# A change to a kernel

A Trainium2 kernel in raw Bass. Each change is traced through the code before it is run; then its result is given, and at the end why.

## The inputs

From the reference program:

~~~python
kernel_name = 'mk_decoder_preln_d2_seqx_r8_ce5e76'
~~~

The reference program's inputs, by name, type and shape:

~~~text
x: float32 [4, 256, 256]
ctx_512: float32 [4, 256, 64]
L0_attn_w_project: float32 [768, 256]
L0_attn_w_out: float32 [256, 256]
L0_xattn_W_k: float32 [64, 64]
L0_xattn_b_k: float32 [64]
L0_xattn_ln_gamma: float32 [256]
L0_xattn_ln_beta: float32 [256]
L0_ffn_w1: float32 [1024, 256]
L0_ffn_w2: float32 [1024, 256]
L0_ffn_w3: float32 [256, 1024]
L1_attn_Wq: float32 [256, 256]
L1_attn_Wk: float32 [256, 64]
L1_attn_Wv: float32 [256, 64]
L1_attn_Wproj: float32 [256, 256]
L1_xattn_Wq: float32 [2048, 256]
L1_xattn_w_kc_q: float32 [16, 128, 192]
L1_xattn_w_kc_kv: float32 [16, 128, 64]
L1_xattn_W_qr: float32 [16, 192, 64]
L1_xattn_W_kr: float32 [16, 64, 64]
L1_xattn_Wo: float32 [256, 2048]
L1_ffn_gate_w: float32 [32, 256]
L1_ffn_gate_bias: float32 [32]
L1_ffn_w1: float32 [32, 256, 128]
L1_ffn_w2: float32 [32, 128, 256]
L1_ffn_w3: float32 [32, 256, 128]
L1_ffn_shared_gate: float32 [256, 256]
L1_ffn_shared_up: float32 [256, 256]
L1_ffn_shared_down: float32 [256, 256]
~~~

## The kernel

This version passes the check below. Parts that the changes do not touch are left out, as marked.

~~~python
from contextlib import ExitStack
import concourse.bass as bass
from concourse import mybir
F32 = mybir.dt.float32
BF16 = mybir.dt.bfloat16
F32R = mybir.dt.float32r
U32 = mybir.dt.uint32
ALU = mybir.AluOpType
ACT = mybir.ActivationFunctionType
AX = mybir.AxisListType
P = 128
D = 256
NB = 4
SEQ = 256
KD = D // P
NT = NB * SEQ // P
NH = 16
HD = D // NH
PAIRS = NH // 2
FF = 1024
GRP = 64
QB = 127.0
ROUND = 12582912.0
# ... lines 24 to 26 left out
NE = 32
# ... lines 28 to 33 left out
EC = 8
NC = NE // EC
SLOTS = EC * CAP
KS = SLOTS // P
STAGES = 6
class Steps:
    def __init__(self, eng, sem):
        self.eng, self.sem, self.done, self.shift = eng, sem, 0, 0
    def mark(self, ins):
        ins.then_inc(self.sem, 1)
        self.done += 1
    def wait(self):
        self.eng.wait_ge(self.sem, self.shift + self.done)
    def wait_apart(self, scrap):
        self.wait()
        self.eng.memset(scrap, 0.0)
    def loop(self, i, first, per):
        self.shift, self.done, self.first, self.per = i * per + first, 0, first, per
    def end(self, count, name):
        assert self.done == self.per, (name, "increments in an iteration:", self.done)
        self.shift, self.done = 0, self.first + count * self.per
# ... lines 55 to 62 left out
def build(nc, a, out):
    ctx = ExitStack()
    with ctx:
        def sb(name, shape, dt=F32):
            return ctx.enter_context(nc.sbuf_tensor(name, shape, dt))
        def sem(name):
            return ctx.enter_context(nc.semaphore(name))
        room = (nc.sbuf_base + 31) // 32 * 32
        sb("shared_room", [P, 4096 + 8])
        def at(name, shape, start, dt=F32):
            return nc.alloc_sbuf_tensor_at(name, shape, dt, offset=room + start)
        bank = ctx.enter_context(nc.psum_tensor("bank", [P, 8, 512], F32))
        X = sb("X", [P, NT, D])
        ident = sb("ident", [P, P])
# ... lines 77 to 85 left out
        stat = sb("stat", [P, 2, 6])
        mv = sb("mv", [P, 2, 2])
        veps = sb("veps", [P, 2])
        rstd = sb("rstd", [P, 2])
        xns = sb("xns", [P, 2, 2, D])
        xn = xns[:, 0]
        xnTs = sb("xnTs", [P, 2, KD, SEQ])
        xnT = xnTs[:, 0]
# ... lines 94 to 128 left out
        early_at = (nc.sbuf_base + 31) // 32 * 32 - room
        early = at("early", [P, 2 * EC * 768], early_at)
        sb("early_room", [P, 2 * EC * 768 + 8])
# ... lines 132 to 140 stand in the diff
        hot = [at(f"hot{i}", [P, NT, SLOTS], early_at + i * NT * SLOTS * 4, F32R) for i in range(2)]
        hotT = at("hotT", [P, NT, KS, P], early_at + 2 * NT * SLOTS * 4, F32R)
        xm = early[:, 8192:8192 + NT * D].rearrange("p (t n) -> p t n", t=NT)
        wabs = sb("wabs", [P, 3])
        wmean = sb("wmean", [P, 3])
# ... lines 146 to 152 stand in the diff
        raw_at = (nc.sbuf_base + 31) // 32 * 32 - room
        raw = at("raw", [P, 16384], raw_at)
        sb("raw_room", [P, 16384 + 8])
# ... lines 156 to 178 left out
        XN = [at(f"XN{i}", [P, NT, D], raw_at + (12288 + i * NT * D) * 4, F32R) for i in range(2)]
# ... lines 180 to 194 left out
        before = later[:, 0:128]
# ... lines 196 to 219 left out
        keep = work[:, 4304:4560].rearrange("p (t e) -> p t e", t=NT)
# ... lines 221 to 226 left out
        s_wff = sem("s_wff")
# ... lines 228 to 234 left out
        mv_ready = sem("mv_ready")
        veps_ready = sem("veps_ready")
        rstd_ready = sem("rstd_ready")
        xn_ready = sem("xn_ready")
        xnTp_ready = sem("xnTp_ready")
        xnT_ready = sem("xnT_ready")
        x_done = sem("x_done")
        dve_steps = [sem(f"dve_steps{p}") for p in range(6)]
# ... lines 243 to 260 left out
        y_ready = sem("y_ready")
# ... lines 262 to 274 left out
        x_half = sem("x_half")
        sexp_ready = sem("sexp_ready")
        wabs_ready = sem("wabs_ready")
# ... lines 278 to 283 stand in the diff
        hq_ready = sem("hq_ready")
        hT_psum = sem("hT_psum")
        hT_ready = sem("hT_ready")
# ... lines 287 to 334 left out
        hot_ready = sem("hot_ready")
# ... lines 336 to 347 left out
        def _(sp):
            def load(dst, src, s):
                sp.dma_start(dst, src).then_inc(s, 16)
# ... lines 351 to 353 left out
            load(causal[:], a["causal"], s_const)
            load(head_rows[:], a["head_rows"], s_const)
            load(wo0, a["w_o0"].rearrange("(k p) n -> p k n", p=P), s_w0)
            load(ctxT[:], a["ctxT"].rearrange("d (b s) -> d b s", b=NB), s_ctx)
            load(ctxk[:], a["ctx"].rearrange("(t p) d -> p t d", p=P), s_ctx)
            load(wk[:], a["w_k"], s_ctx)
            load(bk_col[:], a["b_k"].rearrange("(d o) -> d o", o=1), s_ctx)
# ... lines 361 to 368 stand in the diff
            load(cos1[:], a["cos1"].rearrange("(r p) n -> p r n", p=P), s_w1)
            load(sin1[:], a["sin1"].rearrange("(r p) n -> p r n", p=P), s_w1)
            load(wq_x, a["w_xq"].rearrange("(h p) n -> p h n", p=P), s_wx)
            load(wcq, a["w_cq"].rearrange("(h p) n -> p h n", p=P), s_wx)
            load(wckv, a["w_ckv"].rearrange("(h p) n -> p h n", p=P), s_wx)
            load(wo_x, a["w_xo"].rearrange("(h p) n -> p h n", p=P), s_wx)
            load(wqr, a["w_qr"].rearrange("r (h n) -> r h n", h=NH), s_wx)
# ... lines 376 to 397 left out
            sp.wait_ge(x_done, NB * STAGES + (NC * NT // 2 if STAGES > 5 else 0))
            sp.dma_start(out.rearrange("(t p) d -> p t d", p=P), X[:]).then_inc(s_out, 16)
            sp.wait_ge(s_out, 16)
        @block.gpsimd
        def _(pool):
# ... lines 403 to 409 left out
            def rstd_of(n, eps, mv_s, veps_s, rstd_s):
                pool.wait_ge(mv_s, 2 * (n + 1))
                pool.tensor_tensor(veps[:], mv[:, :, 1], epsilons[:, 0:2] if eps == 1e-5 else epsilons[:, 2:4],
                                   ALU.add).then_inc(veps_s, 1)
                pool.wait_ge(veps_s, n + 1)
                pool.tensor_tensor(rstd[:], veps[:], halfneg[:], ALU.pow).then_inc(rstd_s, 1)
            def norm(n):
                rstd_of(n, 1e-5, mv_ready, veps_ready, rstd_ready)
            def attention(l):
                for u, b, j in slots():
                    v = u + 2
                    if 0 <= v < UNITS:
# ... lines 422 to 426 left out
                        for e in range(2):
                            pool.tensor_tensor(kM[:, v % 2, e, :], kT[:, (v // PAIRS) % 2, g, :],
                                               head_rows[:, 2 * pj + e:2 * pj + e + 1].to_broadcast([P, SEQ]),
                                               ALU.mult).then_inc(kM_ready[l], 1)
                    if j == 5 and b + 2 < NB:
                        norm(b + 2 + 3 * NB * l)
            pool.wait_ge(s_const, 3 * 16)
            attention(0)
            if STAGES > 1:
                pool.wait_ge(s_ctx, 7 * 16)
                with pool.Fori(0, NB) as b:
                    pool.tensor_copy(ctb[:].unsqueeze(1), ctxT[:, bass.ts(b, 1), :]).then_inc(ctb_ready, 1)
# ... lines 439 to 446 stand in the diff
                norm(4 * NB)
                for u, b, h in cross_slots():
                    v = u + 1
                    if 0 <= v < CROSS:
# ... lines 451 to 453 left out
                        for f in range(2):
                            pool.tensor_tensor(qx_r[:, v % 2, f], qx_c[:, v % 2, f], qx_s[:, v % 2, 1 - f],
                                               ALU.add).then_inc(qx_ready, 1)
                    if h == 4 and 0 <= b < NB - 1:
                        norm(4 * NB + b + 1)
            if STAGES > 5:
                pool.wait_ge(mmv_ready, NT)
                pool.tensor_tensor(mveps[:], mmv[:, :, 1], many_halves[:, 1], ALU.add).then_inc(mveps_ready, 1)
                pool.wait_ge(mveps_ready, 1)
                pool.tensor_tensor(mrstd[:], mveps[:], many_halves[:, 0], ALU.pow).then_inc(mrstd_ready, 1)
                for b in range(NB):
# ... lines 465 to 467 left out
                    pool.tensor_tensor(XN[1][:, ts, :], xm[:, ts, :], XN[0][:, ts, :].bitcast(F32),
                                       ALU.subtract).then_inc(XN_trail, 1)
        @block.scalar
        def _(act):
            act.preload_act_table(ACT.Exp)
            def copy_xnT(n):
                act.wait_ge(xnTp_ready, n + 1)
                act.activation(xnT[:], bank[:, 7, :].rearrange("p (k n) -> p k n", k=KD), ACT.Copy).then_inc(xnT_ready, 1)
            def attention(l):
# ... lines 477 to 491 left out
                for u, b, j in slots():
                    if 0 <= u + 1 < UNITS:
                        exps(u + 1)
                    if 0 <= u < UNITS:
                        act.wait_ge(pT_psum[l], u + 1)
                        if u >= 2:
                            act.wait_ge(av_done[l], u - 1)
                        act.activation(probT[:, u % 2, 4:6, :], bank[:, 5, 0:256].rearrange("p (m n) -> p m n", m=2),
                                       ACT.Copy).then_inc(pT5_ready[l], 1)
# ... lines 501 to 507 stand in the diff
                        if j == (4 if l else 2):
                            act.wait_ge(proj[l], (4 * n + 4) if l else (3 * n + 2))
                            act.activation(kT[:, i], shared, ACT.Copy).then_inc(k_ready[l], 1)
                        if l == 0 and j == 3:
                            act.wait_ge(proj[l], 3 * n + 3)
                            act.activation(V[:, i], shared, ACT.Copy).then_inc(v_ready[l], 1)
                    if 0 <= b - 1 < NB and j == 5:
                        act.wait_ge(oT_psum[l], b)
                        act.activation(OT[:], shared, ACT.Copy).then_inc(oT_ready[l], 1)
            attention(0)
            if STAGES > 1:
                with act.Fori(0, NB) as b:
# ... lines 520 to 523 left out
                    act.activation(outT[:], bank[0:DC, 2, 0:SEQ], ACT.Copy, scale=float(D) ** -0.5).then_inc(outT_ready, 1)
                    act.wait_ge(smax_ready, b + 1)
                    for r in range(2):
                        act.activation(prob_x[:, r, :], simg[:, r, :], ACT.Exp, bias=nmax[:, 0, r:r + 1],
                                       accum_out=sums[:, r, 0:1]).then_inc(sexp_ready, 1)
# ... lines 529 to 550 stand in the diff
            if STAGES > 4:
                for h in range(NH):
                    act.wait_ge(fold_psum, h + 1)
                    act.activation(Aq[:, h], bank[:, h % 2, 0:2 * CQ].rearrange("p (k n) -> p k n", k=KD),
                                   ACT.Copy).then_inc(fold_act, 1)
                for g in range(NH // 4):
                    act.wait_ge(fold_psum, NH + g + 1)
                    act.activation(Gq[:, 8 * g:8 * g + 8], bank[0:HC, g % 2, :].rearrange("p (m n) -> p m n", m=8).unsqueeze(
                        2).to_broadcast([HC, 8, 2, DC]), ACT.Copy).then_inc(fold_act, 1)
                for g in range(PAIRS // 2):
                    act.wait_ge(fold_psum, NH + NH // 4 + g + 1)
                    act.activation(Cx[:, 2 * g:2 * g + 2], bank[:, g % 2, :].rearrange("p (j n) -> p j n", j=2),
# ... lines 563 to 569 stand in the diff
                        j = w // 2
                        act.wait_ge(cT_psum, j + 1)
                        act.activation(cT[:, j % 2], bank[:, 2, 256:512], ACT.Copy).then_inc(cT_ready, 1)
# ... lines 573 to 581 left out
                    if 0 <= u < CROSS:
# ... lines 583 to 585 left out
                        act.activation(zz[:, u % 2], bank[:, 2, 0:SEQ], ACT.Copy).then_inc(z_ready, 1)
                    if 0 <= w < CROSS:
                        act.wait_ge(pxT_psum, w + 1)
                        if w >= 2:
# ... lines 590 to 596 stand in the diff
                for b in range(NB):
                    ts = slice(2 * b, 2 * b + 2)
                    act.wait_ge(xmT_psum, b + 1)
                    act.activation(xmT[:, b], bank[:, 6 + b % 2, :].rearrange("p (k n) -> p k n", k=KD), ACT.Copy).then_inc(xmT_ready, 1)
                    act.activation(XN[0][:, ts, :], xm[:, ts, :], ACT.Copy).then_inc(XN_lead, 1)
# ... lines 602 to 604 left out
                for b in range(NB):
# ... lines 606 to 608 left out
                    act.activation(sh_g[:, b % 2], bank[:, 1 + 2 * (b % 2), :].rearrange("p (f n) -> p f n", f=2), ACT.Silu).then_inc(shg_ready, 1)
                act.wait_ge(gat_psum, 1)
                act.activation(bufT, bank[:, 0:2, :], ACT.Copy).then_inc(buf_ready, 1)
                for c in range(NC):
                    act.wait_ge(eh_psum, c + 1)
                    act.activation(h_g, bank[:, 4, :], ACT.Silu).then_inc(eg_ready, 1)
                    for t in range(0, NT, 2):
                        act.wait_ge(hotT_psum, NT * c + t + 1)
                        act.activation(hotT[:, t], bank[:, 2, :].rearrange("p (k n) -> p k n", k=KS), ACT.Copy).then_inc(hotT_even, 1)
# ... lines 618 to 622 left out
                    if c + 1 < NC:
                        act.wait_ge(gat_psum, c + 2)
                        act.activation(bufT, bank[:, 0:2, :], ACT.Copy).then_inc(buf_ready, 1)
        @block.vector
        def _(dve):
            dve.wait_ge(s_const, 3 * 16)
            dve.tensor_copy(ident_h[:], ident[:]).then_inc(casts, 1)
            dve.tensor_copy(causal_h[:], causal[:]).then_inc(casts, 1)
            dve.wait_ge(s_x, 16)
            def norm(n, b, st):
                for r in range(2):
                    st.mark(dve.bn_stats(stat[:, r, :], X[:, bass.ts(b, 2), :][:, r, :]))
                st.wait_apart(scrap[:])
                for r in range(2):
                    dve.bn_aggr(mv[:, r, :], stat[:, r, :]).then_inc(mv_ready, 1)
                dve.wait_ge(mv_ready, 2 * n + 2)
                dve.wait_ge(rstd_ready, n + 1)
                for r in range(2):
                    dve.tensor_scalar(xn[:, r, :], X[:, bass.ts(b, 2), :][:, r, :], mv[:, r, 0:1], rstd[:, r:r + 1],
                                      ALU.subtract, ALU.mult).then_inc(xn_ready, 1)
            def add_y(n, b, col, scale=None):
                dve.wait_ge(y_ready, n + 1)
                xb = X[:, bass.ts(b, 2), :]
                y = col.rearrange("p (r n) -> p r n", r=2)
                if scale is None:
                    dve.tensor_tensor(xb, y, xb, ALU.add).then_inc(x_done, 1)
                else:
                    dve.scalar_tensor_tensor(xb, y, scale, xb, ALU.mult, ALU.add).then_inc(x_done, 1)
            def attention(l, st):
# ... lines 652 to 672 left out
                def rope(n, r):
                    dve.wait_ge(proj[1], 4 * n + r + 1)
                    src = bank[:, 7, 0:320].rearrange("p (h n) -> p h n", n=HD)
# ... lines 676 to 720 left out
            if STAGES > 1:
                st = Steps(dve, dve_steps[1])
                with dve.Fori(0, NB) as b:
                    st.loop(b, 0, 7)
                    dve.wait_ge(x_done, b + 1)
                    norm(b + NB, b, st)
                    dve.wait_ge(kv_psum, b + 1)
                    dve.tensor_tensor(kvj[:], bank[:, 1, 0:2 * DC].rearrange("p (r n) -> p r n", r=2),
                                      bk_row[:].unsqueeze(1).to_broadcast([P, 2, DC]), ALU.add).then_inc(kvj_ready, 1)
# ... lines 730 to 733 left out
                    for r in range(2):
                        dve.bn_aggr(mv[:, r, :], stat[:, r, :]).then_inc(smv_ready, 1)
# ... lines 736 to 740 left out
                    st.wait()
                    st.mark(dve.tensor_tensor(simg, simn, gamma[:].unsqueeze(1).to_broadcast([P, 2, D]), ALU.mult))
                    st.wait()
                    dve.tensor_tensor(simg, simg, beta[:].unsqueeze(1).to_broadcast([P, 2, D]), ALU.add).then_inc(smax_pre, 1)
                    dve.wait_ge(smax_pre, b + 1)
                    dve.tensor_reduce(nmax[:, 0, 0:2], simg, AX.X, ALU.max, negate=True).then_inc(smax_ready, 1)
                    dve.wait_ge(sexp_ready, 2 * b + 2)
                    dve.reciprocal(rsum[:, :, 0], sums[:, :, 0]).then_inc(srcp_ready, 1)
                    dve.wait_ge(srcp_ready, b + 1)
                    for r in range(2):
                        xb = X[:, bass.ts(b, 2), :][:, r, :]
                        o = dve.scalar_tensor_tensor(xb, prob_x[:, r, :], rsum[:, r, 0:1], xb, ALU.mult, ALU.add)
                        if r:
                            o.then_inc(x_done, 1)
                        else:
                            o.then_inc(x_half, 1)
                st.end(NB, "cross attention 0")
            if STAGES > 2:
                dve.wait_ge(s_wff, 3 * 16)
# ... lines 760 to 813 stand in the diff
                attention(1, Steps(dve, dve_steps[3]))
            if STAGES > 4:
                dve.wait_ge(s_wx, 10 * 16)
                st = Steps(dve, dve_steps[4])
                src = ctxk[:].rearrange("p (b r) n -> p b r n", b=NB)
                dve.tensor_tensor(kv_c, src, cosk[:].unsqueeze(1).to_broadcast([P, NB, 2, DC]), ALU.mult).then_inc(kv_parts, 1)
                for f in range(2):
                    o = DC // 2 * f
                    dve.tensor_tensor(kv_s[:, :, :, o:o + 32], src[:, :, :, 32 - o:64 - o],
                                      sink[:, :, o:o + 32].unsqueeze(1).to_broadcast([P, NB, 2, 32]), ALU.mult).then_inc(kv_parts, 1)
                dve.wait_ge(kv_parts, 3)
                for e in range(2):
                    dve.tensor_tensor(kvr[:, :, e, :], kv_c.rearrange("p b r n -> p (b r) n"),
                                      kv_s.rearrange("p b r n -> p (b r) n"), ALU.add).then_inc(kvr_ready, 1)
                def cross_stats(b):
                    for r in range(2):
                        st.mark(dve.bn_stats(stat[:, r, :], X[:, 2 * b + r, :]))
                    st.wait()
                    for r in range(2):
                        dve.bn_aggr(mv[:, r, :], stat[:, r, :]).then_inc(mv_ready, 1)
                def cross_apply(b):
                    dve.wait_ge(mv_ready, 2 * (4 * NB + b) + 2)
                    dve.wait_ge(rstd_ready, 4 * NB + b + 1)
                    for r in range(2):
                        dve.tensor_scalar(xns[:, b % 2, r, :], X[:, 2 * b + r, :], mv[:, r, 0:1], rstd[:, r:r + 1],
                                          ALU.subtract, ALU.mult).then_inc(xn_ready, 1)
                def expert_stats(tiles):
                    dve.wait_ge(x_done, 4 * NB + tiles[-1] // 2 + 1)
                    for t in tiles:
                        st.mark(dve.bn_stats(mstat[:, t, :], X[:, t, :]))
                    st.wait()
                    for t in tiles:
                        dve.bn_aggr(mmv[:, t, :], mstat[:, t, :]).then_inc(mmv_ready, 1)
                dve.wait_ge(x_done, 4 * NB)
# ... lines 848 to 852 left out
                for u, b, h in cross_slots():
# ... lines 854 to 889 left out
                    if b >= 1 and h == 3:
                        dve.wait_ge(y_ready, 3 * NB + b)
                        xb = X[:, 2 * b - 2:2 * b, :]
                        dve.tensor_tensor(xb, bank[:, 7, :].rearrange("p (r n) -> p r n", r=2), xb, ALU.add).then_inc(x_done, 1)
            if STAGES > 5:
# ... lines 895 to 902 left out
                def step(ins):
                    st.mark(ins)
                    st.wait()
# ... lines 906 to 984 left out
                for c in range(NC):
# ... lines 986 to 1008 left out
                    for q in range(NT // 2):
# ... lines 1010 to 1014 left out
                        xb = X[:, 2 * q:2 * q + 2, :]
# ... lines 1016 to 1019 left out
        def _(pe):
            mm, tr = pe.matmul, pe.transpose
            pe.wait_ge(s_const, 3 * 16)
            pe.wait_ge(casts, 2)
            def turn_xn(n, ready=None, count=None, then=None):
                pe.wait_ge(xn_ready if ready is None else ready, 2 * n + 2 if ready is None else count)
                for k in range(KD):
                    for r in range(2):
                        o = tr(bank[:, 7, k * SEQ + r * P:k * SEQ + (r + 1) * P], xn[:, r, k * P:(k + 1) * P], ident[:])
                o.then_inc(xnTp_ready, 1)
                if then:
                    then()
                pe.wait_ge(xnT_ready, n + 1)
            def attention(l):
                def score(u):
# ... lines 1035 to 1041 left out
                    for r in range(2):
# ... lines 1043 to 1046 left out
                        mm(view[:, :, n - P:n], ident_h[:], causal_h[:].unsqueeze(1).to_broadcast([P, 2, P]),
                           start=False, stop=True, skip_group_check=True).then_inc(s_ready[l], 1)
# ... lines 1049 to 1075 left out
                def turned(src, done):
                    for k in range(KD):
                        for r in range(2):
                            o = tr(bank[:, 7, k * SEQ + r * P:k * SEQ + (r + 1) * P], src[:, r, k * P:(k + 1) * P], ident[:])
                    o.then_inc(done, 1)
                def front(n, j):
                    if j == 0:
                        pe.wait_ge(xn_ready, 2 * (n + 3 * NB * l) + 2)
                        if n >= 3:
# ... lines 1085 to 1091 stand in the diff
                        m = j - 1
                        for g in range(2):
                            for k in range(KD):
                                o = mm(bank[:, 7, g * SEQ:(g + 1) * SEQ], wqkv0[:, k, m * D + g * P:m * D + (g + 1) * P],
                                       xnT[:, k, :], start=(k == 0), stop=(k == KD - 1), skip_group_check=True)
# ... lines 1097 to 1119 left out
                def back(n, j):
# ... lines 1121 to 1125 left out
                    if j == 6:
# ... lines 1127 to 1132 left out
                        o.then_inc(y_ready, 1)
# ... lines 1134 to 1146 left out
            if STAGES > 1:
                pe.wait_ge(s_ctx, 7 * 16)
                with pe.Fori(0, NB) as b:
                    pe.wait_ge(ctb_ready, b + 1)
                    for r in range(2):
                        mm(bank[:, 1, r * DC:(r + 1) * DC], ctb[:, r * P:(r + 1) * P], wk[:], start=True, stop=True,
                           skip_group_check=True)
                    mm(bank[0:DC, 0, 0:SEQ], wk[:], ctb[:], start=True, stop=True).then_inc(kv_psum, 1)
# ... lines 1155 to 1161 left out
                    for r in range(2):
                        o = mm(bank[:, 3, r * SEQ:(r + 1) * SEQ], outT[:, r * P:(r + 1) * P], kvT[:], start=True, stop=True,
                               skip_group_check=True)
                    o.then_inc(sim_ready, 1)
            if STAGES > 2:
                pe.wait_ge(setup, 6)
# ... lines 1168 to 1198 stand in the diff
            if STAGES > 4:
                pe.wait_ge(s_wx, 10 * 16)
                for h in range(NH):
# ... lines 1202 to 1214 left out
                for g in range(PAIRS // 2):
                    pe.wait_ge(fold_act, NH + NH // 4 + g - 1)
                    for m in range(4):
                        h, j = 4 * g + m, m // 2
                        o = mm(bank[DC * (m % 2):DC * (m % 2 + 1), g % 2, j * D:(j + 1) * D], wckv[:, h, :], wo_x[:, h, :],
                               start=True, stop=True, skip_group_check=True)
                    o.then_inc(fold_psum, 1)
                pe.wait_ge(fold_act, NH + NH // 4 + PAIRS // 2)
                pe.wait_ge(kvr_ready, 2)
# ... lines 1224 to 1230 stand in the diff
                        bv, hv = v // NH, v % NH
# ... lines 1232 to 1238 stand in the diff
                                       xnTs[:, bv % 2, k, :], start=(k == 0), stop=(k == KD - 1), skip_group_check=True)
                        o.then_inc(qx_psum, 1)
                    if 0 <= u < CROSS:
# ... lines 1242 to 1311 left out
            if STAGES > 5:
# ... lines 1313 to 1342 left out
                def shared_out(b):
                    pe.wait_ge(shh_ready, b + 1)
                    if b >= 2:
                        pe.wait_ge(x_done, 5 * NB + b - 1)
# ... lines 1347 to 1363 left out
                pe.wait_ge(mask_ready, 1)
                mm(bank[:, 4, 0:NT * NE], before, mask.rearrange("p t e -> p (t e)"), start=True, stop=False)
                mm(bank[:, 4, 0:NT * NE], ones[:], seen.rearrange("p t e -> p (t e)"), start=False,
# ... lines 1367 to 1389 stand in the diff
                    if c > 0:
                        pe.wait_ge(hotT_even, NT // 2 * c)
                    for t in range(NT):
                        for part in range(2):
                            o = mm(bank[0:NE, 2, :], wgts[part][:, t, :], hot[i][:, t, :],
                                   start=(t == 0 and part == 0), stop=(t == NT - 1 and part == 1))
# ... lines 1396 to 1412 left out
                    for t in range(NT):
# ... lines 1414 to 1416 left out
                            pe.wait_ge(hotT_even, NT // 2 * c + t // 2)
                        elif t >= 3:
                            pe.wait_ge(hotT_odd, NT // 2 * c + t // 2)
# ... lines 1420 to 1427 stand in the diff
                        s, half = e // 2, CAP * (e % 2)
                        o = mm(bank[half:half + CAP, 6 + s // 2, (s % 2) * D:(s % 2 + 1) * D], h_T[:, e * CAP:(e + 1) * CAP],
# ... lines 1430 to 1436 stand in the diff
                    for q in range(NT // 2):
                        n = c * (NT // 2) + q
                        if q >= 2:
                            pe.wait_ge(x_done, 6 * NB + n - 1)
# ... lines 1441 to 1507 left out
~~~

## The check

Each version is built for the chip and then run in the instruction-level simulator with its race detector on. The run must end, and the outputs must be finite and agree with the reference within bounds. A version can fail by a data race, a semaphore race, a deadlock, NaN or inf, wrong values, a read of memory that it has not written, or a refusal by the build. The simulator fills memory that was never written with NaN and refuses most reads of bytes that still belong to an earlier tile. The race detector takes semaphore waits and drains, with what follows from them, as order. Queue order serves between TensorE's matmuls and transposes, except in the row-tile case below; on another engine it does not order a compute instruction's write after an earlier compute instruction's read, whatever the distance. It also counts as data races, when nothing orders them, two engines on one PSUM bank and 32-partition quadrant, reads included; two matmuls from different row tiles of one tiling mode into one bank and quadrant; and two Pool instructions in which different Q7 cores both read or both write the same 16 partitions, the cores being counted from each operand's start partition. A wait on an engine's compute instruction covers its earlier compute instructions. Most reads of SBUF or PSUM bytes last written under another tensor's name are refused, padding included.

## Change 1, to the kernel above

~~~diff
--- before.py
+++ after.py
@@ -132,9 +132,10 @@
         wqkv0 = early[:, 0:1536].rearrange("p (k n) -> p k n", k=KD)
         wo0 = early[:, 1536:2048].rearrange("p (k n) -> p k n", k=KD)
         w_ff = early[:, 2048:2048 + 6144]
-        s1 = w_ff[:, 0:2048].rearrange("p (k n) -> p k n", k=KD)
-        s2 = w_ff[:, 2048:4096].rearrange("p (k n) -> p k n", k=KD)
+        w_in = [w_ff[:, 2048 * i:2048 * (i + 1)].rearrange("p (k n) -> p k n", k=KD) for i in range(2)]
+        s_in = [at(f"s_in{i}", [P, KD, FF], early_at + (2048 + 2048 * i) * 4, F32R) for i in range(2)]
         s3 = w_ff[:, 4096:6144].rearrange("p (k n) -> p k n", k=FF // P)
+        xqT = at("xqT", [P, 2, 2, KD, SEQ], early_at + 8192 * 4, F32R)
         Aq = early[:, 0:6144].rearrange("p (h k n) -> p h k n", h=NH, k=KD)
         Gq = early[0:HC, 6144:10240].rearrange("p (m e n) -> p m e n", m=2 * NH, e=2)
         Cx = early[:, 10240:12288].rearrange("p (j n) -> p j n", j=PAIRS)
@@ -146,7 +147,7 @@
         gmax = sb("gmax", [P, 2, 16])
         grcp = sb("grcp", [P, 2, 16])
         gscl = sb("gscl", [P, 2, 16])
-        xq = xn
+        gscl_h = sb("gscl_h", [P, 2, 16])
         gate_f = work[:, 0:2048].rearrange("p (r n) -> p r n", r=2)
         hid = work[:, 2048:4096].rearrange("p (r n) -> p r n", r=2)
         hidT = work[:, 4096:6144].rearrange("p (r m n) -> p r m n", r=2, m=8)
@@ -278,6 +279,10 @@
         wmean_psum = sem("wmean_psum")
         sign_ready = sem("sign_ready")
         xq_ready = sem("xq_ready")
+        xqT_psum = sem("xqT_psum")
+        xqT_lead = sem("xqT_lead")
+        xqT_ready = sem("xqT_ready")
+        hq_rounded = sem("hq_rounded")
         hid_psum = sem("hid_psum")
         gate_ready = sem("gate_ready")
         hid_used = sem("hid_used")
@@ -361,8 +366,8 @@
             load(bk_row[:], a["b_k"].rearrange("(o d) -> o d", o=1).to_broadcast([P, DC]), s_ctx)
             load(gamma[:], a["gamma"].rearrange("(o d) -> o d", o=1).to_broadcast([P, D]), s_ctx)
             load(beta[:], a["beta"].rearrange("(o d) -> o d", o=1).to_broadcast([P, D]), s_ctx)
-            load(s1, a["w_f1"].rearrange("(k p) n -> p k n", p=P), s_wff)
-            load(s2, a["w_f2"].rearrange("(k p) n -> p k n", p=P), s_wff)
+            load(w_in[0], a["w_f1"].rearrange("(k p) n -> p k n", p=P), s_wff)
+            load(w_in[1], a["w_f2"].rearrange("(k p) n -> p k n", p=P), s_wff)
             load(s3, a["w_f3"].rearrange("(k p) n -> p k n", p=P), s_wff)
             load(wqkv1[:], a["w_qkv1"].rearrange("(k p) n -> p k n", p=P), s_w1)
             load(wo1[:], a["w_o1"].rearrange("(k p) n -> p k n", p=P), s_w1)
@@ -439,8 +444,15 @@
                     norm(b + NB)
                     rstd_of(b, 1e-6, smv_ready, sveps_ready, srstd_ready)
             if STAGES > 2:
-                with pool.Fori(0, NB) as b:
-                    norm(b + 2 * NB)
+                norm(2 * NB)
+                for t in range(-1, NT):
+                    if t % 2 == 1 and (t + 1) // 2 + 1 < NB:
+                        norm(2 * NB + (t + 1) // 2 + 1)
+                    if t >= 0:
+                        pool.wait_ge(hq_rounded, t + 1)
+                        hg = hid[:, t % 2, :].rearrange("p (g n) -> p g n", n=GRP)
+                        pool.tensor_tensor(hg, hg, gscl_h[:, t % 2, :].unsqueeze(2).to_broadcast([P, 16, GRP]),
+                                           ALU.mult).then_inc(hq_ready, 1)
             if STAGES > 3:
                 attention(1)
             if STAGES > 4:
@@ -501,7 +513,7 @@
                     n, i = b + 1, (b + 1) % 2
                     if 0 <= n < NB:
                         if j == 0:
-                            copy_xnT(n + 3 * NB * l)
+                            copy_xnT(n + 2 * NB * l)
                         if j == (3 if l else 1):
                             act.wait_ge(proj[l], (4 * n + 3) if l else (3 * n + 1))
                             act.activation(qT[:, i], shared, ACT.Copy, scale=float(HD) ** -0.5).then_inc(q_ready[l], 1)
@@ -529,22 +541,31 @@
             if STAGES > 2:
                 act.preload_act_table(ACT.Silu)
                 act.wait_ge(wabs_ready, 3)
-                for w in (s1, s2, s3):
-                    act.activation(w, w, ACT.Sign).then_inc(sign_ready, 1)
+                for w, signs in ((w_in[0], s_in[0][:]), (w_in[1], s_in[1][:]), (s3, s3)):
+                    act.activation(signs, w, ACT.Sign).then_inc(sign_ready, 1)
                 act.wait_ge(wmean_psum, 1)
                 act.activation(wmean[:], bank[:, 6, 0:3], ACT.Copy, scale=1.0 / (D * FF)).then_inc(sign_ready, 1)
                 act.wait_ge(sign_ready, 4)
-                with act.Fori(0, NB) as b:
-                    copy_xnT(b + 2 * NB)
-                    for r in range(2):
+                def lead_xqT(b):
+                    act.wait_ge(xqT_psum, b + 1)
+                    if b >= 2:
+                        act.wait_ge(hid_psum, 2 * (2 * b - 2))
+                    act.activation(xqT[:, b % 2, 0], bank[:, 7, :].rearrange("p (k n) -> p k n", k=KD), ACT.Copy).then_inc(xqT_lead, 1)
+                lead_xqT(0)
+                for t in range(-1, NT):
+                    if t + 1 < NT:
                         for c in range(2):
-                            act.wait_ge(hid_psum, b * 4 + (2 * r + c + 1))
-                            act.activation(gate_f[:, r, c * 512:(c + 1) * 512], bank[:, 2 * c, :], ACT.Silu,
+                            act.wait_ge(hid_psum, 2 * (t + 1) + c + 1)
+                            if t >= 1:
+                                act.wait_ge(hid_used, 2 * (t - 1) + c + 1)
+                            act.activation(gate_f[:, (t + 1) % 2, c * 512:(c + 1) * 512], bank[:, 2 * c, :], ACT.Silu,
                                            scale=wmean[:, 0:1]).then_inc(gate_ready, 1)
-                    for r in range(2):
-                        act.wait_ge(hT_psum, b * 2 + (r + 1))
-                        act.activation(hidT[:, r], bank[:, 4:6, :].rearrange("p a (m n) -> p (a m) n", m=4),
+                    if t >= 0:
+                        act.wait_ge(hT_psum, t + 1)
+                        act.activation(hidT[:, t % 2], bank[:, 4:6, :].rearrange("p a (m n) -> p (a m) n", m=4),
                                        ACT.Copy).then_inc(hT_ready, 1)
+                    if t >= 0 and t % 2 == 0 and t // 2 + 1 < NB:
+                        lead_xqT(t // 2 + 1)
             if STAGES > 3:
                 act.preload_act_table(ACT.Exp)
                 attention(1)
@@ -563,7 +584,7 @@
                                    ACT.Copy).then_inc(fold_act, 1)
                 act.wait_ge(kvrT_psum, 1)
                 act.activation(kk[:, :, 0, :], bank[:, 5:7, :].rearrange("p a (b n) -> p (a b) n", b=2), ACT.Copy).then_inc(kk_lead, 1)
-                copy_xnT(4 * NB)
+                copy_xnT(3 * NB)
                 for u, b, h in cross_slots():
                     w = u - 4
                     if w >= 0 and w % 2 == 1:
@@ -590,7 +611,7 @@
                             act.wait_ge(cx_psum, w - 1)
                         act.activation(pxT[:, w % 2], bank[:, 5, :].rearrange("p (k n) -> p k n", k=2), ACT.Copy).then_inc(pxT_ready, 1)
                     if h == 8 and 0 <= b < NB - 1:
-                        act.wait_ge(xnTp_ready, 4 * NB + b + 2)
+                        act.wait_ge(xnTp_ready, 3 * NB + b + 2)
                         act.activation(xnTs[:, (b + 1) % 2], bank[:, u % 2, :].rearrange("p (k n) -> p k n", k=KD),
                                        ACT.Copy).then_inc(xnT_ready, 1)
             if STAGES > 5:
@@ -760,54 +781,79 @@
                 for n in range(3):
                     dve.tensor_reduce(wabs[:, n:n + 1], w_ff[:, 2048 * n:2048 * (n + 1)], AX.X, ALU.add,
                                       apply_absolute_value=True).then_inc(wabs_ready, 1)
-                def scales(m, k):
-                    st.mark(dve.tensor_scalar_max(gscl[:, m, 0:k], gmax[:, m, 0:k], 1e-5))
+                st = Steps(dve, dve_steps[2])
+                def step(ins):
+                    st.mark(ins)
                     st.wait()
-                    st.mark(dve.reciprocal(grcp[:, m, 0:k], gscl[:, m, 0:k]))
+                def scales(m, k, keep):
+                    step(dve.tensor_scalar_max(gscl[:, m, 0:k], gmax[:, m, 0:k], 1e-5))
+                    step(dve.reciprocal(grcp[:, m, 0:k], gscl[:, m, 0:k]))
+                    st.mark(dve.tensor_scalar_mul(grcp[:, m, 0:k], grcp[:, m, 0:k], QB))
+                    step(dve.tensor_scalar_mul(keep, gscl[:, m, 0:k], 1.0 / QB))
+                def ffn_stats(b):
+                    dve.wait_ge(x_done, NB + b + 1)
+                    for r in range(2):
+                        st.mark(dve.bn_stats(stat[:, r, :], X[:, 2 * b + r, :]))
                     st.wait()
-                    st.mark(dve.tensor_scalar_mul(grcp[:, m, 0:k], grcp[:, m, 0:k], QB))
-                    st.mark(dve.tensor_scalar_mul(gscl[:, m, 0:k], gscl[:, m, 0:k], 1.0 / QB))
-                    st.wait()
-                st = Steps(dve, dve_steps[2])
-                with dve.Fori(0, NB) as b:
-                    st.loop(b, 0, 23)
-                    dve.wait_ge(x_done, b + (NB + 1))
-                    norm(b + 2 * NB, b, st)
-                    dve.wait_ge(xn_ready, b * 2 + (4 * NB + 2))
-                    xg = xn[:].rearrange("p r (g n) -> p (r g) n", n=GRP)
-                    st.mark(dve.tensor_reduce(gmax[:, 0, 0:8], xg, AX.X, ALU.max, apply_absolute_value=True))
-                    st.wait()
-                    scales(0, 8)
-                    st.mark(dve.tensor_tensor(xg, xg, grcp[:, 0, 0:8].unsqueeze(2).to_broadcast([P, 8, GRP]), ALU.mult))
-                    st.wait()
-                    st.mark(dve.tensor_scalar(xg, xg, ROUND, -ROUND, ALU.add, ALU.add))
-                    st.wait()
-                    dve.tensor_tensor(xg, xg, gscl[:, 0, 0:8].unsqueeze(2).to_broadcast([P, 8, GRP]),
+                    for r in range(2):
+                        dve.bn_aggr(mv[:, r, :], stat[:, r, :]).then_inc(mv_ready, 1)
+                def ffn_tokens(b):
+                    dve.wait_ge(mv_ready, 2 * (2 * NB + b) + 2)
+                    dve.wait_ge(rstd_ready, 2 * NB + b + 1)
+                    x = xns[:, b % 2]
+                    for r in range(2):
+                        dve.tensor_scalar(x[:, r, :], X[:, 2 * b + r, :], mv[:, r, 0:1], rstd[:, r:r + 1],
+                                          ALU.subtract, ALU.mult).then_inc(xn_ready, 1)
+                    dve.wait_ge(xn_ready, 2 * (2 * NB + b) + 2)
+                    xg = x.rearrange("p r (g n) -> p (r g) n", n=GRP)
+                    step(dve.tensor_reduce(gmax[:, 0, 0:8], xg, AX.X, ALU.max, apply_absolute_value=True))
+                    scales(0, 8, gscl[:, 0, 8:16])
+                    step(dve.tensor_tensor(xg, xg, grcp[:, 0, 0:8].unsqueeze(2).to_broadcast([P, 8, GRP]), ALU.mult))
+                    step(dve.tensor_scalar(xg, xg, ROUND, -ROUND, ALU.add, ALU.add))
+                    dve.tensor_tensor(xg, xg, gscl[:, 0, 8:16].unsqueeze(2).to_broadcast([P, 8, GRP]),
                                       ALU.mult).then_inc(xq_ready, 1)
-                    def hidden(r):
-                        for c in range(2):
-                            dve.wait_ge(gate_ready, b * 4 + (2 * r + c + 1))
-                            o = slice(c * 512, (c + 1) * 512)
-                            dve.scalar_tensor_tensor(hid[:, r, o], bank[:, 2 * c + 1, :], wmean[:, 1:2], gate_f[:, r, o],
-                                                     ALU.mult, ALU.mult).then_inc(hid_used, 1)
-                    def quant(r):
-                        hg = hid[:, r, :].rearrange("p (g n) -> p g n", n=GRP)
-                        dve.wait_ge(hid_used, b * 4 + (2 * r + 2))
-                        st.mark(dve.tensor_reduce(gmax[:, r, :], hg, AX.X, ALU.max, apply_absolute_value=True))
-                        st.wait()
-                        scales(r, 16)
-                        st.mark(dve.tensor_tensor(hg, hg, grcp[:, r, :].unsqueeze(2).to_broadcast([P, 16, GRP]), ALU.mult))
-                        st.wait()
-                        st.mark(dve.tensor_scalar(hg, hg, ROUND, -ROUND, ALU.add, ALU.add))
-                        st.wait()
-                        dve.tensor_tensor(hg, hg, gscl[:, r, :].unsqueeze(2).to_broadcast([P, 16, GRP]),
-                                          ALU.mult).then_inc(hq_ready, 1)
-                    hidden(0)
-                    quant(0)
-                    hidden(1)
-                    quant(1)
-                    add_y(b + NB, b, bank[:, 6, :], wmean[:, 2:3])
-                st.end(NB, "feed forward 0")
+                def trail_xqT(b):
+                    dve.wait_ge(xqT_lead, b + 1)
+                    dve.tensor_tensor(xqT[:, b % 2, 1], bank[:, 7, :].rearrange("p (k n) -> p k n", k=KD),
+                                      xqT[:, b % 2, 0].bitcast(F32), ALU.subtract).then_inc(xqT_ready, 1)
+                def ffn_hidden(t):
+                    for c in range(2):
+                        dve.wait_ge(gate_ready, 2 * t + c + 1)
+                        if t >= 2 and c == 0:
+                            dve.wait_ge(hT_psum, t - 1)
+                        o = slice(c * 512, (c + 1) * 512)
+                        dve.scalar_tensor_tensor(hid[:, t % 2, o], bank[:, 2 * c + 1, :], wmean[:, 1:2], gate_f[:, t % 2, o],
+                                                 ALU.mult, ALU.mult).then_inc(hid_used, 1)
+                def ffn_quant(t):
+                    hg = hid[:, t % 2, :].rearrange("p (g n) -> p g n", n=GRP)
+                    dve.wait_ge(hid_used, 2 * t + 2)
+                    step(dve.tensor_reduce(gmax[:, 1, :], hg, AX.X, ALU.max, apply_absolute_value=True))
+                    scales(1, 16, gscl_h[:, t % 2, :])
+                    step(dve.tensor_tensor(hg, hg, grcp[:, 1, :].unsqueeze(2).to_broadcast([P, 16, GRP]), ALU.mult))
+                    dve.tensor_scalar(hg, hg, ROUND, -ROUND, ALU.add, ALU.add).then_inc(hq_rounded, 1)
+                ffn_stats(0)
+                ffn_tokens(0)
+                trail_xqT(0)
+                dve.wait_ge(sign_ready, 4)
+                for t in range(-1, NT + 1):
+                    if t % 2 == 1 and (t + 1) // 2 + 1 < NB:
+                        ffn_stats((t + 1) // 2 + 1)
+                    if 0 <= t < NT:
+                        ffn_quant(t)
+                    n = t // 2 + 1
+                    prepare = t >= 0 and t % 2 == 0 and n < NB
+                    if prepare:
+                        ffn_tokens(n)
+                    if t + 1 < NT:
+                        ffn_hidden(t + 1)
+                    if prepare:
+                        trail_xqT(n)
+                    if t >= 2 and t % 2 == 0:
+                        b = t // 2 - 1
+                        dve.wait_ge(y_ready, NB + b + 1)
+                        xb = X[:, 2 * b:2 * b + 2, :]
+                        dve.scalar_tensor_tensor(xb, bank[:, 6, :].rearrange("p (r n) -> p r n", r=2), wmean[:, 2:3], xb,
+                                                 ALU.mult, ALU.add).then_inc(x_done, 1)
             if STAGES > 3:
                 dve.wait_ge(s_w1, 4 * 16)
                 dve.wait_ge(x_done, 3 * NB)
@@ -1085,7 +1131,7 @@
                             pe.wait_ge(x_done, 3 * NB * l + n - 2)
                         turned(xns[:, n % 2], xnTp_ready)
                     elif j == 1:
-                        pe.wait_ge(xnT_ready, n + 3 * NB * l + 1)
+                        pe.wait_ge(xnT_ready, n + 2 * NB * l + 1)
                     if l == 0 and j in (1, 2):
                         if j == 2:
                             pe.wait_ge(q_ready[0], n + 1)
@@ -1168,31 +1214,52 @@
                 pe.wait_ge(wabs_ready, 3)
                 mm(bank[:, 6, 0:3], ones[:], wabs[:], start=True, stop=True).then_inc(wmean_psum, 1)
                 pe.wait_ge(sign_ready, 4)
-                with pe.Fori(0, NB) as b:
-                    turn_xn(b + 2 * NB, xq_ready, b + 1)
-                    def hidden(r):
-                        for c in range(2):
-                            if r == 1:
-                                pe.wait_ge(hid_used, b * 4 + (c + 1))
-                            for w, src in enumerate((s1, s2)):
-                                for k in range(KD):
-                                    o = mm(bank[:, 2 * c + w, :], xnT[:, k, r * P:(r + 1) * P], src[:, k, c * 512:(c + 1) * 512],
-                                           start=(k == 0), stop=(k == KD - 1))
-                            o.then_inc(hid_psum, 1)
-                    hidden(0)
-                    hidden(1)
-                    for r in range(2):
-                        pe.wait_ge(hq_ready, b * 2 + (r + 1))
-                        if r:
-                            pe.wait_ge(hT_ready, b * 2 + 1)
+                def turn_xq(b):
+                    pe.wait_ge(xq_ready, b + 1)
+                    if b >= 1:
+                        pe.wait_ge(xqT_ready, b)
+                    for k in range(KD):
+                        for r in range(2):
+                            o = tr(bank[:, 7, k * SEQ + r * P:k * SEQ + (r + 1) * P], xns[:, b % 2, r, k * P:(k + 1) * P], ident[:])
+                    o.then_inc(xqT_psum, 1)
+                def ffn_in(t):
+                    b, r = t // 2, t % 2
+                    pe.wait_ge(xqT_ready, b + 1)
+                    for c in range(2):
+                        if t >= 1:
+                            pe.wait_ge(hid_used, 2 * (t - 1) + c + 1)
+                        for w in range(2):
+                            for k in range(KD):
+                                for part in range(2):
+                                    o = mm(bank[:, 2 * c + w, :], xqT[:, b % 2, part, k, r * P:(r + 1) * P],
+                                           s_in[w][:, k, c * 512:(c + 1) * 512], start=(k == 0 and part == 0),
+                                           stop=(k == KD - 1 and part == 1))
+                        o.then_inc(hid_psum, 1)
+                def ffn_out(t):
+                    pe.wait_ge(hT_ready, t + 1)
+                    if t >= 2 and t % 2 == 0:
+                        pe.wait_ge(x_done, 2 * NB + t // 2)
+                    r = t % 2
+                    for m in range(FF // P):
+                        o = mm(bank[:, 6, r * D:(r + 1) * D], hidT[:, r, m, :], s3[:, m, :], start=(m == 0),
+                               stop=(m == FF // P - 1), skip_group_check=True)
+                    if r:
+                        o.then_inc(y_ready, 1)
+                turn_xq(0)
+                for t in range(-1, NT + 1):
+                    if t + 1 < NT:
+                        ffn_in(t + 1)
+                    if 1 <= t:
+                        ffn_out(t - 1)
+                    if 0 <= t < NT:
+                        pe.wait_ge(hq_ready, t + 1)
+                        if t >= 1:
+                            pe.wait_ge(hT_ready, t)
                         for m in range(FF // P):
-                            o = tr(bank[:, 4 + m // 4, (m % 4) * P:(m % 4 + 1) * P], hid[:, r, m * P:(m + 1) * P], ident[:])
+                            o = tr(bank[:, 4 + m // 4, (m % 4) * P:(m % 4 + 1) * P], hid[:, t % 2, m * P:(m + 1) * P], ident[:])
                         o.then_inc(hT_psum, 1)
-                        pe.wait_ge(hT_ready, b * 2 + (r + 1))
-                        for m in range(FF // P):
-                            o = mm(bank[:, 6, r * D:(r + 1) * D], hidT[:, r, m, :], s3[:, m, :], start=(m == 0),
-                                   stop=(m == FF // P - 1), skip_group_check=True)
-                    o.then_inc(y_ready, 1)
+                    if t >= 0 and t % 2 == 0 and t // 2 + 1 < NB:
+                        turn_xq(t // 2 + 1)
             if STAGES > 3:
                 pe.wait_ge(s_w1, 4 * 16)
                 attention(1)
@@ -1224,7 +1291,7 @@
                 for t in range(NT):
                     o = tr(bank[:, 5 + t // 4, (t % 4) * P:(t % 4 + 1) * P], kvr[:, t].rearrange("p e n -> p (e n)"), ident[:])
                 o.then_inc(kvrT_psum, 1)
-                turn_xn(4 * NB)
+                turn_xn(3 * NB, xn_ready, 2 * (4 * NB) + 2)
                 for u, b, h in cross_slots():
                     v = u + 1
                     if v < CROSS:
@@ -1232,7 +1299,7 @@
                         if v >= 2:
                             pe.wait_ge(qx_cs, 2 * (v - 1))
                         if hv == 10 and bv < NB - 1:
-                            pe.wait_ge(xnT_ready, 4 * NB + bv + 2)
+                            pe.wait_ge(xnT_ready, 3 * NB + bv + 2)
                         for f in range(2):
                             for k in range(KD):
                                 o = mm(bank[0:HC, v % 2, f * SEQ:(f + 1) * SEQ], Aq[:, hv, k, f * HC:(f + 1) * HC],
@@ -1367,23 +1434,23 @@
                    stop=True).then_inc(pos_psum, 1)
                 shared_out(2)
                 shared_out(3)
-                def gather(c, k):
-                    if k == 0:
+                def gather(c, k, t):
+                    if k == 0 and t == 0:
                         if c > 0:
                             pe.wait_ge(buf_ready, c)
                         else:
                             pe.wait_ge(XN_lead, NB)
                             pe.wait_ge(XN_trail, NB)
                             pe.wait_ge(esig_ready, 1)
-                    for t in range(NT):
-                        pe.wait_ge(hot_ready, NT * c + t + 1)
-                        for part in range(2):
-                            o = mm(bank[:, k, :], XN[part][:, t, k * P:(k + 1) * P], hot[c % 2][:, t, :],
-                                   start=(t == 0 and part == 0), stop=(t == NT - 1 and part == 1))
-                    if k == KD - 1:
+                    pe.wait_ge(hot_ready, NT * c + t + 1)
+                    for part in range(2):
+                        o = mm(bank[:, k, :], XN[part][:, t, k * P:(k + 1) * P], hot[c % 2][:, t, :],
+                               start=(t == 0 and part == 0), stop=(t == NT - 1 and part == 1), skip_group_check=True)
+                    if k == KD - 1 and t == NT - 1:
                         o.then_inc(gat_psum, 1)
-                for k in range(KD):
-                    gather(0, k)
+                for t in range(NT):
+                    for k in range(KD):
+                        gather(0, k, t)
                 for c in range(NC):
                     i = c % 2
                     pe.wait_ge(weights_ready, 1)
@@ -1420,8 +1487,8 @@
                         for k in range(KS):
                             o = tr(bank[:, 2 + t % 2, k * P:(k + 1) * P], hot[i][:, t, k * P:(k + 1) * P].bitcast(F32), ident[:])
                         o.then_inc(hotT_psum, 1)
-                    if c + 1 < NC:
-                        gather(c + 1, 0)
+                        if c + 1 < NC:
+                            gather(c + 1, 0, t)
                     pe.wait_ge(eh_ready, c + 1)
                     pe.wait_ge(x_done, 6 * NB + c * (NT // 2))
                     for e in range(EC):
@@ -1430,7 +1497,8 @@
                                ew[:, i, 2, e * D:(e + 1) * D], start=True, stop=True, skip_group_check=True)
                     o.then_inc(ob_psum, 1)
                     if c + 1 < NC:
-                        gather(c + 1, 1)
+                        for t in range(NT):
+                            gather(c + 1, 1, t)
                     pe.wait_ge(ob_ready, KS * (c + 1))
                     pe.wait_ge(hotT_even, NT // 2 * (c + 1))
                     pe.wait_ge(hotT_odd, NT // 2 * (c + 1))
~~~

### Trace

1. Hunks in order.
   - `w_in`, `s_in0/1` (F32R) over `early` columns 2048..6144; `xqT` (F32R) over 8192..10240.
   - `gscl_h`, 128 bytes per partition, replaces alias `xq`.
   - Four semaphores: `xqT_psum`, `xqT_lead`, `xqT_ready`, `hq_rounded`.
   - The loads of w_f1 and w_f2 go to `w_in`.
   - Pool: norms unrolled, final hidden multiply moved here.
   - ACT: counts of `copy_xnT` lowered by NB, Sign into `s_in`, feed-forward unrolled with `lead_xqT`.
   - DVE: feed-forward rewritten and pipelined, with `trail_xqT`.
   - PE: the same with `turn_xq`, `ffn_in`, `ffn_out`, banks 0..7.
   - `gather` takes t: k alternates for chunk 0, and chunk c+1's bank 0 goes between the transposes of chunk c.

2. Aliases. Does a read meet bytes written under another name? `early` columns 2048..8192 are DMA-written as `early`. ACT Sign reads `w_in[i]` (`early`) and writes `s_in[i]` over the same bytes, after `wabs_ready, 3`, so the DVE reductions are over. PE reads `s_in[w]` after `sign_ready, 4`; s3 stays under `early`. `xqT` holds 2·2·2·256 = 2048 columns, clear of w_ff; ACT writes part 0 and DVE part 1 under `xqT` before PE reads. Later `Aq` and `Gq` are rewritten as `early` by ACT after `fold_psum`, a later PE instruction than every `ffn_in`. Consistent.

3. Operands. `ffn_in` multiplies F32R by F32R, 512 columns into one bank, both operands produced by rounding writes. `trail_xqT` has one PSUM input and one SBUF input, which VectorE permits. Pool's final hidden multiply touches only `hid` and `gscl_h`, both SBUF. The lead plus residual restores the precision of the token operand; signs are exact.

4. Issue order, by hand.
   - DVE: stats0, tokens0, trail0; t=-1 stats1, hidden0; t=0 quant0, tokens1, hidden1, trail1; t=1 stats2, quant1, hidden2; t=2 quant2, tokens2, hidden3, trail2, add 0; t=8 add 3.
   - PE: turn0, in0; t=0 in1, tr0, turn1; t=1 in2, out0, tr1; t=2 in3, out1, tr2, turn2; t=8 out7.
   - ACT: lead0, gate0; t=0 gate1, hT0, lead1; t=1 gate2, hT1.
   - Pool: norm8, norm9, mul0, norm10, mul1, mul2, norm11, mul3.

5. Is there a cycle? in2 needs `xqT_ready` 2 from trail1, which needs lead1, which needs turn1, after tr0, needing mul0, needing quant0; hidden1 before trail1 needs only in1 and gate1. norm10 precedes mul1 on Pool, and stats2 precedes quant1 on DVE. At t=2, add 0 waits `y_ready` 5 from out1, issued before tr2. out2 waits `x_done` 9, which add 0 gives at DVE t=2; in4 before it needs trail2, ahead of that add. At the end, tr7 needs mul7, hT7 follows, out7 gives `y_ready` 8 and add 3 closes. No cycle.

6. Bank conflicts. `ffn_in(t)` waits `hid_used, 2(t-1)+c+1`: DVE's read of bank 2c+1 is over, and ACT's read of bank 2c too through `gate_ready`. Bank 7: `turn_xq(b)` waits `xqT_ready, b`, and DVE reads it only after ACT's `xqT_lead`. Banks 4 and 5: tr(t) waits `hT_ready, t`. Bank 6: out(2b) waits `x_done` 8+b, which is add b-1. Its two column groups are closed one after the other; the Trainium skill's PSUM page says a start clears bits and not data, so the finished half survives. These hold.

7. Buffer reuse.
   - `hid[t%2]`: hidden(t) waits `hT_psum, t-1`, the transpose of tile t-2; that also follows mul(t-2), so `gscl_h[t%2]`, rewritten in quant(t), is free.
   - `gate_f`: ACT waits `hid_used` for tile t-1 before writing tile t+1.
   - `hidT[t%2]`: hT(t) waits tr(t), issued after out(t-1) and so after out(t-2).
   - `xqT[b%2]`: lead2 waits `hid_psum` 4, tiles 0 and 1; lead3 waits 8.
   - `xns[b%2]`: trail(b-2), passed on DVE, implies turn(b-2) finished.
   - `gscl[:,0,8:16]`: read last by the xq multiply; trail(n) follows it through `xq_ready`.

8. DVE statistics. `wait_apart` is gone, but `st.wait()` still orders bn_stats before bn_aggr. `stat` and `mv` are rewritten after `mv_ready`, `rstd_ready` and `xn_ready` were waited on in tokens(b-1). Pool's `veps` write in norm9 follows the pow of norm8, since DVE waited `rstd_ready` 9 before the bn_aggr that meets `mv_ready` 20. In `scales`, the last `step` covers the unwaited grcp multiply before it. `step` and `st` are rebound only after these calls.

9. Counts. xnTp/xnT formerly gave 4+4+4+4 before cross attention; without the feed-forward they reach 8 before attention 1 and 12 before cross, matching `2 * NB * l`, `copy_xnT(3 * NB)` and `3 * NB + b + 2`. `xn_ready` still gains 2 per block, so 2·16+2 = 34 in the new `turn_xn` is right, as are `mv_ready`, `rstd_ready`, `y_ready` and `x_done`. Left-out lines in attention and cross may name xnT counts; they are unseen.

10. Hand-over to attention 1. Banks 1 and 3 were last read by hidden7 and banks 0 and 2 by gate7 before it, both of which `hq_ready` 8 follows; banks 4 and 5 by hT8; bank 7 by trail3, waited on in in6; bank 6 by add 3, before DVE's `x_done, 3 * NB` and hence the next `xn_ready`. Ordered.

11. Gather. For chunk 0, k=0 uses bank 0 and k=1 bank 1, so interleaved accumulation clears nothing of the other. Bank 1's shared-expert reads precede `shh_ready` 4, waited on in `shared_out(3)`. In the loop, bank 0 accumulates between transposes into banks 2 and 3. Could PE stall? After tr0 of chunk c it waits `hot_ready` 8(c+1)+1; that hangs only if DVE copies the odd `hotT` of chunk c before making the next `hot` tile. The DVE loop (986 to 1008) is left out. `buf_ready, c+1` is met by the copy for chunk c, already made.

12. Weighing. The riskiest new accesses are the two-slot `xqT` rewrite, closed by `act.wait_ge(hid_psum, 2 * (2 * b - 2))`, and the shared `hid`, closed by `dve.wait_ge(hT_psum, t - 1)`. The remaining doubt is a hang in the interleaved gather against unseen DVE lines. On the printed lines the version is expected to pass.

Verdict before the run: it passes the check (chance of passing: 80 in 100).

### Result

The version passed the check.

## Why change 1 passed

A near version deadlocked:

~~~text
DeadlockException: Deadlock detected!
simulate(): machine quiescent with 57 timeline(s) still parked — deadlock:
  core 0 I-110: parked on SemWait { wait: SyncWait { sync_type: semaphore, id: 190, ant_name: Some("fold_act"), wait_mode: sem_ge_imm, wait_value: Some(24), wait_reg: None }, receive_overhead_ns: 0 }
  core 0 I-1175: parked on SemWait { wait: SyncWait { sync_type: semaphore, id: 117, ant_name: Some("xnTp_ready"), wait_mode: sem_ge_imm, wait_value: Some(13), wait_reg: None }, receive_overhead_ns: 8 }
[cut]
~~~

From that version to this one:

~~~diff
--- before.py
+++ after.py
@@ -514,5 +514,5 @@
                     if 0 <= n < NB:
                         if j == 0:
-                            copy_xnT(n + 3 * NB * l)
+                            copy_xnT(n + 2 * NB * l)
                         if j == (3 if l else 1):
                             act.wait_ge(proj[l], (4 * n + 3) if l else (3 * n + 1))
@@ -585,5 +585,5 @@
                 act.wait_ge(kvrT_psum, 1)
                 act.activation(kk[:, :, 0, :], bank[:, 5:7, :].rearrange("p a (b n) -> p (a b) n", b=2), ACT.Copy).then_inc(kk_lead, 1)
-                copy_xnT(4 * NB)
+                copy_xnT(3 * NB)
                 for u, b, h in cross_slots():
                     w = u - 4
@@ -612,5 +612,5 @@
                         act.activation(pxT[:, w % 2], bank[:, 5, :].rearrange("p (k n) -> p k n", k=2), ACT.Copy).then_inc(pxT_ready, 1)
                     if h == 8 and 0 <= b < NB - 1:
-                        act.wait_ge(xnTp_ready, 4 * NB + b + 2)
+                        act.wait_ge(xnTp_ready, 3 * NB + b + 2)
                         act.activation(xnTs[:, (b + 1) % 2], bank[:, u % 2, :].rearrange("p (k n) -> p k n", k=KD),
                                        ACT.Copy).then_inc(xnT_ready, 1)
@@ -1132,5 +1132,5 @@
                         turned(xns[:, n % 2], xnTp_ready)
                     elif j == 1:
-                        pe.wait_ge(xnT_ready, n + 3 * NB * l + 1)
+                        pe.wait_ge(xnT_ready, n + 2 * NB * l + 1)
                     if l == 0 and j in (1, 2):
                         if j == 2:
@@ -1292,5 +1292,5 @@
                     o = tr(bank[:, 5 + t // 4, (t % 4) * P:(t % 4 + 1) * P], kvr[:, t].rearrange("p e n -> p (e n)"), ident[:])
                 o.then_inc(kvrT_psum, 1)
-                turn_xn(4 * NB)
+                turn_xn(3 * NB, xn_ready, 2 * (4 * NB) + 2)
                 for u, b, h in cross_slots():
                     v = u + 1
@@ -1300,5 +1300,5 @@
                             pe.wait_ge(qx_cs, 2 * (v - 1))
                         if hv == 10 and bv < NB - 1:
-                            pe.wait_ge(xnT_ready, 4 * NB + bv + 2)
+                            pe.wait_ge(xnT_ready, 3 * NB + bv + 2)
                         for f in range(2):
                             for k in range(KD):
~~~

The easiest break is a count: moving the feed-forward to `turn_xq` and `lead_xqT` takes four transposes off `xnTp_ready` and `xnT_ready`, yet the later waits on them are absolute. Before the change they had received 12 increments ahead of attention 1; now they have 8, from attention 0 and the first cross attention. The line that keeps ACT right is `copy_xnT(n + 2 * NB * l)`: for n = 0 and l = 1 it waits for 9, which the first `turned` of attention 1 supplies.

The near version kept `3 * NB * l`, so ACT waited for 13, the value in the message for `xnTp_ready`. PE could raise it only to 9 before its own `pe.wait_ge(xnT_ready, n + 3 * NB * l + 1)`, also 13, held it; neither could go on. The wait on `fold_act` for 24 is likely downstream, because ACT makes those increments after attention 1. The cross hunks carry the same shift: 17 would have been asked where 13 is reached. There `turn_xn(3 * NB, xn_ready, 2 * (4 * NB) + 2)` also keeps 34 for `xn_ready`, which still gains two per block.

The deciding rule, that a wait needs as many increments as its value, comes from the code and the message.

On a chip. No chip run of this version is shown, and a pass in the simulator leaves that open.

The trace in hindsight. The forecast was right. Step 9 decided it: it recounts 8 transposes before attention 1 and 12 before cross attention, which are exactly the values the near version missed. It also recounts 34 for `xn_ready`, which the near version's `turn_xn(4 * NB)` had right. A slip in step 10: its hT8 should be hT7, the copy that brings `hT_ready` to 8, and its conclusion stands. Steps 5 to 8 recount correctly: `x_done` 9 for the third tile's output, `hid_psum` 4 and 8 for the last two leads, and `mv_ready` 20. Step 12 names `xqT` and `hid` as the riskiest accesses rather than this count. Step 9 left unseen counts in attention and cross attention open, and step 11 left a hang against unseen DVE lines open; the pass settles both for the simulator.

To carry over. When a change moves some producers off a shared semaphore, recount every later absolute wait on it on all engines, and keep apart the counts of semaphores that still advance at the old rate.
